# A change to a kernel

A Trainium2 kernel in raw Bass. Each change is traced through the code before it is run; then its result is given, and at the end why.

## The inputs

From the reference program:

~~~python
kernel_name = 'mk_recurrent_d2_jaxref_r8_05c400'
~~~

The reference program's inputs, by name, type and shape:

~~~text
L0_attn_X: float32 [4, 1024, 128]
L0_attn_W_qkv: float32 [128, 3072]
L0_attn_W_out: float32 [1024, 128]
L0_ffn_router_w: float32 [8, 128]
L0_ffn_w_fc: float32 [8, 512, 128]
L0_ffn_w_proj: float32 [8, 128, 512]
L0_ffn_shared_fc: float32 [512, 128]
L0_ffn_shared_proj: float32 [128, 512]
L1_attn_dt: float32 [64]
L1_attn_A: float32 [64]
L1_attn_Bmat: float32 [128, 64]
L1_attn_C: float32 [64, 128]
L1_attn_D: float32 [128]
L1_attn_norm_w: float32 [128]
L1_ffn_w_gate: float32 [352, 128]
L1_ffn_w_up: float32 [352, 128]
L1_ffn_w_down: float32 [128, 352]
~~~

## The kernel

This version passes the check below. Parts that the changes do not touch are left out, as marked.

~~~python
import concourse.bass as bass
from concourse import mybir
from contextlib import ExitStack
F32 = mybir.dt.float32
F32R = mybir.dt.float32r
U32 = mybir.dt.uint32
ALU = mybir.AluOpType
ACT = mybir.ActivationFunctionType
AX = mybir.AxisListType
B, T, D = 4, 1024, 128
NT = B * T
P = 128
TILES = NT // P
TPB = T // P
CH = 512
NCH = NT // CH
H, DH = 16, 64
# ... lines 18 to 25 stand in the diff
S = 64
INNER = 352
IB = [(0, 128), (128, 128), (256, 96)]
BLK = 16
LN_EPS = 1e-5
RMS_EPS = 1e-6
def attention_early(nc, ctx, g):
    sb, pb, sem = g.scope(ctx)
    g.qkv = sb("qkv_raw", [P, PAIRS, 3, 2 * DH], F32)
    g.wout = sb("wout_raw", [P, PAIRS, D], F32)
    g.w_hi = sb("w_hi", [P, 3, 2 * DH], F32R)
    g.w_lo = sb("w_lo", [P, 3, 2 * DH], F32R)
    g.wo = [sb(f"wo{i}", [P, D], F32) for i in range(2)]
# ... lines 39 to 45 stand in the diff
    g.w_staged = sem("w_staged")
    g.wlo_staged = sem("wlo_staged")
    g.add_done = sem("add_done")
def rest_of_w_qkv(nc, g, src):
    nc.gpsimd.tensor_tensor(g.w_lo[:, :, :].rearrange("p c d -> p (c d)"), src,
                            g.w_hi[:, :, :].rearrange("p c d -> p (c d)").bitcast(F32), ALU.subtract).then_inc(g.wlo_staged, 1)
def layer0_norm_and_router(nc, ctx, g):
    sb, pb, sem = g.scope(ctx)
    x_tok = g.x_tok[:, :].rearrange("p (n d) -> p n d", d=D)
    stats = sb("ln_stats", [P, 2, TPB, 6], F32)
    mv = sb("ln_mean_var", [P, B, TPB, 2], F32)
    var_eps = sb("ln_var_eps", [P, B, TPB], F32)
    rstd = sb("ln_rstd", [P, B, TPB], F32)
    mhalf = sb("ln_mhalf", [P, TPB], F32)
    rw_raw = sb("rw_raw", [P, E], F32)
    rw_hi = sb("rw_hi", [P, E], F32R)
    rw_lo = sb("rw_lo", [P, E], F32R)
    logits = sb("logits", [P, TILES, E], F32)
    top = sb("top", [P, TILES, 8], F32)
    top_i = sb("top_i", [P, TILES, 8], U32)
    top_f = sb("top_f", [P, TILES, 2], F32)
    gap = sb("gap", [P, TILES], F32)
    ratio = sb("ratio", [P, TILES], F32)
    total = sb("total", [P, TILES], F32)
    pick = [sb(f"pick{k}", [P, TILES, E], F32) for k in range(2)]
    picks = sb("picks", [P, TILES, E], F32)
    iota8 = sb("iota8", [P, E], F32)
    before = sb("before", [P, P], F32)
    ones = sb("ln_ones", [P, P], F32)
    carry = sb("carry", [P, E, TILES], F32)
    tile_no = sb("tile_no", [P, ROUTED], F32)
    row_no = sb("row_no", [P, 1], F32)
    zeros = sb("zeros", [P, ROUTED * CH * D // P // 4], F32)
    in_tile = sb("in_tile", [P, E, TILES], F32)
    up_to = sb("up_to", [P, E, TILES], F32)
    count = sb("count", [P, E], U32)
    fills = sb("fills", [P, E], F32)
    ends = sb("ends", [P, E], F32)
    starts = sb("starts", [P, E], F32)
    base = sb("base", [P, E, TILES], F32)
    row = sb("row", [P, TILES, E], F32)
    mine = [sb(f"mine{k}", [P, TILES, E], F32) for k in range(2)]
    pos_f = sb("pos_f", [P, 2, TILES], F32)
    past = sb("past", [P, ROUTED, E], F32)
    owner = sb("owner", [P, ROUTED], F32)
# ... lines 91 to 117 left out
    with nc.Block() as block:
        @block.sync
        def _(sp):
# ... lines 121 to 129 left out
            sp.dma_start(g.mask[DH:K2R, :, :], g.inp["mask_d"]).then_inc(g.attn_w_in, 16)
            sp.wait_ge(zeros_done, 1)
            rows = g.rows[:, :].rearrange("(k p n) d -> k p (n d)", k=4, p=P)
            for k in range(4):
                sp.dma_start(rows[k], zeros[:, :]).then_inc(zeroed, 16)
            sp.wait_ge(zeroed, 64)
        @block.gpsimd
        def _(pool):
            nc.gpsimd.memset(mhalf[:, :], -0.5).then_inc(mh_done, 1)
            pool.wait_ge(mh_done, 1)
            for b in range(B):
                pool.wait_ge(var_done, b + 1)
                nc.gpsimd.tensor_tensor(rstd[:, b, :], var_eps[:, b, :], mhalf[:, :], ALU.pow).then_inc(rstd_done, 1)
                if b == 0:
                    nc.gpsimd.memset(ones[:, :], 1.0).then_inc(mh_done, 1)
                    nc.gpsimd.memset(zeros[:, :], 0.0).then_inc(zeros_done, 1)
# ... lines 146 to 148 left out
            for p in range(2):
                for x in range(2):
                    nc.gpsimd.memset(g.K2[p][x][DH:K2R, :].bitcast(F32), 1.0).then_inc(g.add_done, 1)
            pool.wait_ge(g.add_done, 4)
            nc.gpsimd.memset(g.probs[:, :, :], 0.0).then_inc(g.preset, 1)
            nc.gpsimd.memset(g.ones[:, :], 1.0).then_inc(g.preset, 1)
            for x in range(2):
                nc.gpsimd.memset(g.psum_k[1][x][:, :], 1.0).then_inc(g.add_done, 1)
            nc.gpsimd.memset(g.sT[:, :], 0.0).then_inc(g.preset, 1)
            pool.sem_inc(g.add_done, ADD0 - 6)
# ... lines 159 to 172 left out
        def _(v):
# ... lines 174 to 190 left out
            def normalise(b):
                v.wait_ge(rstd_done, b + 1)
                for t in range(TPB):
                    x = x_tok[:, b * TPB + t, :]
                    ins = nc.vector.tensor_scalar(x, x, mv[:, b, t, 0:1], rstd[:, b, t:t + 1], ALU.subtract, ALU.mult)
# ... lines 196 to 199 left out
            def two_largest(b):
                r = tiles(b)
                wide = [P, TPB, E]
                io = iota8[:, :].unsqueeze(1).to_broadcast(wide)
# ... lines 204 to 214 left out
                for k in range(2):
                    ins = nc.vector.tensor_tensor(pick[k][:, r, :], io, top_f[:, r, k:k + 1].to_broadcast(wide), ALU.is_equal)
# ... lines 217 to 241 left out
            step(nc.vector.tensor_tensor(g.weight[:, 1, :], g.weight[:, 0, :], ratio[:, :], ALU.mult))
            v.wait_ge(n_ready, 2)
            step(nc.vector.tensor_copy(in_tile[:, :, :], ps_n[1][:, :].rearrange("p (t e) -> p e t", e=E)))
            step(nc.vector.tensor_tensor_scan(up_to[:, :, :].rearrange("p e t -> p (e t)"), carry[:, :, :].rearrange("p e t -> p (e t)"),
                                              in_tile[:, :, :].rearrange("p e t -> p (e t)"), 0.0, ALU.mult, ALU.add))
# ... lines 247 to 249 left out
            step(nc.vector.tensor_tensor_scan(ends[:, :], ones[:, 0:E], fills[:, :], 0.0, ALU.mult, ALU.add))
            step(nc.vector.tensor_tensor(starts[:, :], ends[:, :], fills[:, :], ALU.subtract))
            step(nc.vector.scalar_tensor_tensor(base[:, :, :], starts[:, :].unsqueeze(2).to_broadcast([P, E, TILES]), float(CH),
                                                up_to[:, :, :], ALU.mult, ALU.add))
# ... lines 254 to 256 left out
            for k in range(2):
                ins = nc.vector.tensor_tensor(mine[k][:, :, :], pick[k][:, :, :], row[:, :, :], ALU.mult)
# ... lines 259 to 263 left out
            step(nc.vector.tensor_tensor(past[:, :, :], tile_no[:, :].unsqueeze(2).to_broadcast([P, ROUTED, E]),
                                         ends[:, :].unsqueeze(1).to_broadcast([P, ROUTED, E]), ALU.is_ge))
            step(nc.vector.tensor_reduce(owner[:, :], past[:, :, :], AX.X, ALU.add))
            step(nc.vector.tensor_scalar(owner[:, :], owner[:, :], float(E - 1), float(P), ALU.min, ALU.mult))
            step(nc.vector.tensor_scalar(g.tile_w[:, :], owner[:, :], row_no[:, 0:1], None, ALU.add))
        @block.tensor
        def _(pe):
# ... lines 271 to 302 left out
            nc.tensor.matmul(ps_n[1][:, :], ones[:, :], ones_of, start=True, stop=True).then_inc(n_ready, 1)
def expert_tiles(nc, ctx, g, routed):
    sb, pb, sem = g.scope(ctx)
# ... lines 306 to 383 left out
    with nc.Block() as block:
# ... lines 385 to 398 left out
        def _(pe):
# ... lines 400 to 406 left out
            def up(i, q):
                s, j = divmod(q, FT)
                if j == 0:
# ... lines 410 to 412 left out
                    elif is_int(i, 0) and s == 0:
# ... lines 414 to 426 left out
            def down(i, q):
                s, j = divmod(q, FT)
                if j == 0:
                    if routed:
                        pe.wait_ge(dnlo_done, i * NS + s + 1)
                    elif is_int(i, 0) and s == 0:
# ... lines 433 to 457 left out
            pe.sem_inc(down_done, NH)
            pe.sem_inc(y_ready, NO)
# ... lines 460 to 476 left out
        def _(act):
            def weights(i, s, part):
# ... lines 479 to 481 left out
                elif not (is_int(i, 0) and s < NW):
# ... lines 483 to 523 left out
            act.sem_inc(relu_done, NZ)
            act.sem_inc(o_done, NO)
# ... lines 526 to 545 left out
        def _(pool):
# ... lines 547 to 560 left out
            def body(i):
                for q in range(NB):
# ... lines 563 to 568 left out
                    nc.gpsimd.tensor_tensor(r2[:, q % NH, :], r[:, q % NZ, :], r[:, q % NZ, :], ALU.mult).then_inc(sq_done, 1)
# ... lines 570 to 573 left out
            pool.sem_inc(sq_done, NZ)
# ... lines 575 to 581 left out
        def _(v):
# ... lines 583 to 590 left out
            def square(i, q):
                v.wait_ge(relu_done, NZ + i * NB + q + 1)
                v.wait_ge(lo_done, i * NB + q + 1)
                nc.vector.tensor_tensor(r2[:, q % NH, :], r[:, q % NZ, :], r[:, q % NZ, :], ALU.mult).then_inc(sq_done, 1)
# ... lines 595 to 610 left out
                        continue
                    if j == 0 and tile(i, s + 1):
                        tokens(*tile(i, s + 1))
                    if j == 1 and tile(i, s + 1):
                        rest(*tile(i, s + 1), 0)
                    if j == 1 and tile(i, s - 3):
                        token_rows(*tile(i, s - 3))
                    if j == 2 and not (is_int(i, 0) and s == 0):
                        rest(i, s, 1)
            v.sem_inc(lo_done, NH)
            if routed:
                v.sem_inc(y_done, 1)
                tokens(0, 0)
            else:
                v.sem_inc(sq_done, NZ)
            rest(0, 0, 0)
            rest(0, 0, 1)
            turns(v, body)
            for q in range(NB - SPLIT, NB):
                low(LAST, q)
            if routed:
                for s in range(NS - 3, NS):
                    token_rows(LAST, s)
                return
            gate = g.gate[:, :].rearrange("p (t d) -> p t d", d=D)
            for b in range(B):
                v.wait_ge(y_ready, NO + b + 1)
                for k in range(2):
                    v.wait_ge(y_in[b][k], TPB * 16)
                    for t in range(b * TPB, (b + 1) * TPB):
                        other = ps_2[:, t % TPB * P:(t % TPB + 1) * P] if k == 0 else gate[:, t, :]
                        ins = nc.vector.scalar_tensor_tensor(gate[:, t, :], y[k][:, t, :], g.weight[:, k, t:t + 1], other, ALU.mult, ALU.add)
                    ins.then_inc((sum_step, sum_done)[k], 1)
                    if k == 0:
                        v.wait_ge(sum_step, b + 1)
def layer0_attention(nc, ctx, g):
    sb, pb, sem = g.scope(ctx)
    N = B * PAIRS
    KT = T // P
    STEPS = 2 * KT
    CK = 2 * STEPS
    SCALE = DH ** -0.5
    HALVES = 16
    PER_STEP = HALVES // KT
    EARLY = 2
# ... lines 656 to 661 stand in the diff
    Q1 = [[sb(f"Q1_{p}{x}", [P, T], F32R) for x in range(2)] for p in range(2)]
    Q2 = [[sb(f"Q2_{p}{x}", [K2R, T], F32R) for x in range(2)] for p in range(2)]
    K1 = [[sb(f"K1_{p}{x}", [P, T], F32R) for x in range(2)] for p in range(2)]
    vT = sb("vT", [P, T], F32)
    V = [sb(f"V{p}", [P, KT, 2 * DH], F32) for p in range(2)]
    rden = sb("rden", [P, CH], F32)
    attn = sb("attn", [P, CH], F32)
    mxh = sb("mxh", [P, NM, 2], F32)
    mx = sb("mx", [P, NM], F32)
    warm = sb("warm", [P, 1], F32)
    x_rows = sb("x_rows", [P, D], F32)
    at_rows = sb("at_rows", [P, 2, 1], U32)
    ps_s = [pb(f"ps_s{i}", [P, CH]) for i in range(2)]
    ps_m = [pb(f"ps_m{i}", [P, CH]) for i in range(2)]
    ps_v = [pb(f"ps_v{i}", [P, CH]) for i in range(2)]
    ps_x = [pb(f"ps_x{i}", [P, CH]) for i in range(2)]
    s_ready = sem("s_ready")
    p_done = sem("p_done")
    pv_done = sem("pv_done")
    m_ready = sem("m_ready")
    m_done = sem("m_done")
    mx_done = sem("mx_done")
    q2_done = sem("q2_done")
    x_ready = sem("x_ready")
    hi_done = sem("qk_hi_done")
    k_copied = sem("k_copied")
    q_copied = sem("q_copied")
    xa_done = sem("xa_done")
    xv_done = sem("xv_done")
# ... lines 691 to 698 stand in the diff
    DVE_AT = {1: ["K0"], 2: ["K1"], 3: ["rec1 0", "rec1 1"], 4: ["Q0"], 5: ["rec1 2", "rec1 3"], 6: ["attn1"],
              7: ["max1"], 8: ["out1"], 9: ["Q1"], 11: ["rec0 0", "rec0 1"], 12: ["rec0 2", "rec0 3"], 13: ["attn0"],
              15: ["max0", "out0"]}
    LAST = ["den1", "out1"]
    PLACE = {name: i for i, (name, _, _) in enumerate(LIST)}
    STEP = {t: [name for name, step, _ in LIST if step == t] for t in range(STEPS)}
    READER = {name: r for name, _, r in LIST}
    PER = {c: sum(r == c for r in READER.values()) for c in "av"}
    AHEAD = {c: sum(READER[n] == c for n in FIRST) for c in "av"}
    READ = {"a": xa_done, "v": xv_done}
    def nth(n, name):
        if n is N:
            return N * len(LIST) + len(FIRST) + LAST.index(name) + 1
        return FIRST.index(name) + 1 if n is None else n * len(LIST) + len(FIRST) + PLACE[name] + 1
    def reads(n, name):
        c = READER[name]
        if n is None:
            return sum(READER[k] == c for k in FIRST[:FIRST.index(name) + 1])
        if n is N:
            return N * PER[c] + AHEAD[c] + LAST.index(name) + 1
        return n * PER[c] + AHEAD[c] + sum(r == c for _, _, r in LIST[:PLACE[name] + 1])
    def rounded(n, name):
        names = FIRST if n is None else [k for k, _, _ in LIST]
        upto = sum(k[0] in "KQ" for k in names[:names.index(name) + 1])
        return upto if n is None else n * 4 + 4 + upto
    def bank(n, name):
        u = FIRST.index(name) + 1 if n is None else len(FIRST) + 1 + PLACE[name]
        return ps_x[u % 2]
    def added(t):
        hf, kt = divmod(t, KT)
        return hf * ADDS + 2 * max(kt, 1)
    def half_rows(t):
        unit, at = divmod(t + KT + EARLY, KT)
        return unit, range(at * PER_STEP, (at + 1) * PER_STEP)
    def pairs(eng):
        with eng.Fori(0, N // 2) as i:
            for par in range(2):
                yield i * 2 + par, par
    with nc.Block() as block:
        @block.sync
        def _(sp):
            def copies(n, par):
                for name in ("K0", "K1", "Q0", "Q1"):
                    sp.wait_ge(hi_done, rounded(n, name))
                    cols = slice(int(name[1]) * CH, (int(name[1]) + 1) * CH)
                    if n is None and name == "K1":
                        sp.wait_ge(k_copied, COPIED // 2)
                    for x in range(2):
                        if name[0] == "K":
                            sp.dma_start(K1[par][x][DH:P, cols].bitcast(F32), K1[par][x][0:DH, cols].bitcast(F32)).then_inc(k_copied, 16)
                        else:
                            sp.dma_start(Q2[par][x][0:DH, cols].bitcast(F32), Q1[par][x][0:DH, cols].bitcast(F32)).then_inc(q_copied, 16)
            copies(None, 0)
            for n, par in pairs(sp):
                copies(n, 1 - par)
            sp.wait_ge(k_copied, COPIED * (N + 1))
            sp.wait_ge(q_copied, COPIED * (N + 1))
        @block.tensor
        def _(pe):
            def other(n, par, name, b):
                o = bank(n, name)
                if n is None:
                    i = FIRST.index(name)
                    if i >= 2:
                        pe.wait_ge(READ[READER[FIRST[i - 2]]], reads(n, FIRST[i - 2]))
                elif n is N:
                    pe.wait_ge(xa_done, N * PER["a"] + AHEAD["a"])
                    pe.wait_ge(xv_done, N * PER["v"] + AHEAD["v"])
                elif PLACE[name] >= 2:
                    before = LIST[PLACE[name] - 2][0]
                    pe.wait_ge(READ[READER[before]], reads(n, before))
                elif name == "K0":
                    pe.wait_ge(xv_done, n * PER["v"] + AHEAD["v"])
                else:
                    pe.wait_ge(xa_done, n * PER["a"] + AHEAD["a"])
                if name[0] in "KQ" or name in ("V0", "V1"):
                    c = "QKV".index(name[0])
                    tok = bass.ds(b * T + int(name[1]) * CH, CH)
                    if name == "K0":
                        pe.wait_ge(w_staged, 1 if n is None else n + 2)
                        pe.wait_ge(wlo_staged, 1 if n is None else n + 2)
                    nc.tensor.matmul(o[:, :], w_hi[:, c, :], g.xh[:, tok], start=True, stop=False)
                    nc.tensor.matmul(o[:, :], w_hi[:, c, :], g.xl[:, tok], start=False, stop=False)
                    ins = nc.tensor.matmul(o[:, :], w_lo[:, c, :], g.xh[:, tok], start=False, stop=True)
                elif name in ("VT0", "VT1"):
                    pe.wait_ge(xa_done, reads(n, "V" + name[2]))
                    for t in range(CH // P):
                        col = int(name[2]) * CH + t * P
                        ins = nc.tensor.transpose(o[:, t * P:(t + 1) * P], vT[:, col:col + P], g.ident[:, :])
                elif name in ("max0", "max1"):
                    unit = 0 if n is None else n * 2 + (1 if name == "max1" else 2)
                    pe.wait_ge(mx_done, unit + 1)
                    ins = nc.tensor.matmul(o[DH:K2R, 0:P], mx[:, :], g.ident[:, :], start=True, stop=True)
                elif name in ("den0", "den1"):
                    hf = int(name[3])
                    pe.wait_ge(add_done, ADD0 + n * 2 * ADDS + (0 if hf else ADDS))
                    for x in range(2):
                        rows = slice(x * DH, (x + 1) * DH)
                        ins = nc.tensor.matmul(o[rows, :], ones[:, :], psum_k[hf][x][:, :], start=True, stop=True)
                else:
                    hf = int(name[3])
                    pe.wait_ge(attn_done, n * 2 + (1 if hf else 2))
                    ins = nc.tensor.matmul(o[:, :], wo[1 - par if hf else par][:, :], attn[:, :], start=True, stop=True)
                ins.then_inc(x_ready, 1)
            def half_row(unit, i, par, hf):
                x, t, kh = i // 4 % 2, i % 4, i // 8
                if not (isinstance(unit, int) and unit * HALVES + i < 2):
                    pe.wait_ge(m_done, unit * HALVES + i - 1)
# ... lines 807 to 817 stand in the diff
            pe.wait_ge(preset, 3)
            for name in FIRST:
                other(None, 0, name, 0)
                for i in FIRST_HALVES.get(name, ()):
                    if i == 0:
                        pe.wait_ge(xv_done, reads(None, "Q0"))
                        pe.wait_ge(k_copied, COPIED // 2)
                    if i == HALVES // 2:
                        pe.wait_ge(xv_done, reads(None, "K1"))
                        pe.wait_ge(k_copied, COPIED)
                    half_row(0, i, 0, 0)
# ... lines 829 to 835 stand in the diff
                    hf, kt = divmod(t, KT)
                    keys, qs = slice(kt * P, (kt + 1) * P), slice(hf * CH, (hf + 1) * CH)
                    if t == 0:
                        pe.wait_ge(q_copied, COPIED * (n + 1))
                    if kt == 0:
                        pe.wait_ge(q2_done, n * 4 + 2 * hf + 2)
                    if t == KT - EARLY:
                        pe.wait_ge(xv_done, reads(n, "Q0"))
                        pe.wait_ge(k_copied, COPIED * (n + 2))
                    if t == STEPS - EARLY:
                        pe.wait_ge(xv_done, reads(n, "Q1"))
                    unit, halves = half_rows(t)
                    for x in range(2):
                        if t:
                            pe.wait_ge(p_done, n * CK + 2 * t + x - 1)
                        nc.tensor.matmul(ps_s[x][:, :], K1[par][x][:, keys], Q1[par][x][:, qs], start=True, stop=False)
                        nc.tensor.matmul(ps_s[x][:, :], K2[par][x][:, keys], Q2[par][x][:, qs],
# ... lines 853 to 864 stand in the diff
        def _(act):
            def stage(n, par):
                nc.scalar.activation(wo[1 - par][:, :], wout[:, bass.ds((n + 1) % PAIRS, 1), :].rearrange("p a d -> p (a d)"), ACT.Copy)
                nc.scalar.activation(w_hi[:, :, :].rearrange("p c d -> p (c d)"),
                                     qkv[:, bass.ds((n + 2) % PAIRS, 1), :, :].rearrange("p a c d -> p (a c d)"),
                                     ACT.Copy).then_inc(w_staged, 1)
            def read(n, name, par):
                if READER[name] == "v" and name[0] not in "KQ":
                    return
                o = bank(n, name)
                act.wait_ge(x_ready, nth(n, name))
                if name[0] in "KQ":
                    cols = slice(int(name[1]) * CH, (int(name[1]) + 1) * CH)
                    for x in range(2):
                        rows = o[x * DH:(x + 1) * DH, :]
                        ins = nc.scalar.activation((K1 if name[0] == "K" else Q1)[par][x][0:DH, cols], rows, ACT.Copy)
                    ins.then_inc(hi_done, 1)
                elif name in ("V0", "V1"):
                    cols = slice(int(name[1]) * CH, (int(name[1]) + 1) * CH)
                    nc.scalar.activation(vT[:, cols], o[:, :], ACT.Copy).then_inc(xa_done, 1)
                elif name in ("VT0", "VT1"):
                    half = int(name[2])
                    tiles = V[par][:, 4 * half:4 * half + 4, :].rearrange("p t d -> p (t d)")
                    nc.scalar.activation(tiles, o[:, :], ACT.Copy).then_inc(xa_done, 1)
            act.wait_ge(preset, 3)
            nc.scalar.activation(warm[:, :], ones[:, 0:1], ACT.Exp)
            for name in FIRST:
                read(None, name, 0)
                if name == "V1":
                    nc.scalar.activation(w_hi[:, :, :], qkv[:, 1, :, :], ACT.Copy).then_inc(w_staged, 1)
            for n, par in pairs(act):
                for t in range(STEPS):
                    for x in range(2):
# ... lines 898 to 908 stand in the diff
                    if t == 12:
# ... lines 910 to 915 stand in the diff
                nc.gpsimd.tensor_copy(x_rows[:, :], g.x_tok[:, bass.ds(n * D, D)]).then_inc(picked, 1)
                nc.gpsimd.tensor_copy(at_rows[:, :, :], g.pos[:, :, bass.ds(n, 1)]).then_inc(picked, 1)
            def scatter(k):
                nc.gpsimd.indirect_dma_start(g.rows[:, :], bass.IndirectOffsetOnAxis(ap=at_rows[:, k, 0:1], axis=0),
                                             x_rows[:, :], None).then_inc(scattered, 16)
            pick(0)
            for n, par in pairs(pool):
                for t in range(STEPS):
                    hf, kt = divmod(t, KT)
                    if t == 1:
                        pool.wait_ge(picked, n * 2 + 2)
                    if kt == 1:
                        pool.wait_ge(x_ready, nth(n, "den1") if hf else nth(n, "den0") - len(LIST))
                    if kt:
                        for x in range(2):
                            k = 2 * t + x
                            pool.wait_ge(p_done, n * CK + k + 1)
                            if kt > 1:
                                pool.wait_ge(add_done, ADD0 + n * 2 * ADDS + hf * ADDS + 2 * (kt - 2) + x + 1)
                            acc = psum_k[hf][x][:, :]
                            nc.gpsimd.tensor_tensor(acc, probs[:, (k - 2) % NPR, :] if kt == 1 else acc,
                                                    probs[:, k % NPR, :], ALU.add).then_inc(add_done, 1)
                    if kt == 1:
                        scatter(hf)
                    if t == 12:
                        pool.wait_ge(w_staged, n + 3)
                        rest_of_w_qkv(nc, g, qkv[:, bass.ds((n + 2) % PAIRS, 1), :, :].rearrange("p a c d -> p (a c d)"))
                pool.wait_ge(scattered, (n + 1) * 2 * 16)
                pick((n + 1) % TILES)
            pool.wait_ge(scattered, 2 * TILES * 16)
        @block.vector
        def _(v):
            def half_max(unit, i):
                v.wait_ge(m_ready, unit * HALVES + i + 1)
                if i == 0 and not (isinstance(unit, int) and unit == 0):
                    v.wait_ge(mx_done, unit)
                nc.vector.tensor_reduce(mxh[:, i % 8, i // 8:i // 8 + 1], ps_m[i % 2][:, :], AX.X, ALU.max).then_inc(m_done, 1)
                if i == HALVES - 1:
                    v.wait_ge(m_done, unit * HALVES + HALVES)
                    nc.vector.tensor_reduce(mx[:, :], mxh[:, :, :], AX.X, ALU.max).then_inc(mx_done, 1)
            def inverse(n, hf, part):
                name = f"den{hf}"
                cols = slice(part * P, (part + 1) * P)
                v.wait_ge(x_ready, nth(n, name))
                ins = nc.vector.reciprocal(rden[:, cols], bank(n, name)[:, cols])
                if part == PARTS - 1:
                    ins.then_inc(xv_done, 1)
            def normalise(n, hf):
                v.wait_ge(xv_done, reads(n, f"den{hf}"))
                if hf == 0:
                    v.wait_ge(pv_done, n * CK + CK // 2)
                nc.vector.tensor_tensor(attn[:, :], ps_v[hf][:, :], rden[:, :], ALU.mult).then_inc(attn_done, 1)
            def read(n, name, par):
                if READER[name] != "v":
                    return
                o = bank(n, name)
                if name[0] in "KQ":
                    v.wait_ge(hi_done, rounded(n, name))
                    cols = slice(int(name[1]) * CH, (int(name[1]) + 1) * CH)
                    for x in range(2):
                        hi = K1 if name[0] == "K" else Q1
                        low = K2[par][x][0:DH, cols] if name[0] == "K" else Q1[par][x][DH:P, cols]
                        ins = nc.vector.tensor_tensor(low, o[x * DH:(x + 1) * DH, :], hi[par][x][0:DH, cols].bitcast(F32), ALU.subtract)
                    ins.then_inc(xv_done, 1)
                elif name[:3] == "max":
                    hf = int(name[3])
                    v.wait_ge(x_ready, nth(n, name))
                    for x in range(2):
# ... lines 984 to 990 stand in the diff
                else:
                    unit = n * 2 + (B * PAIRS * 2 - 1 if name == "out1" else 0)
                    v.wait_ge(x_ready, nth(n, name))
                    pair = unit // 2 % N
                    tok = bass.ds(pair // PAIRS * T + int(name[3]) * CH, CH)
                    nc.vector.tensor_tensor(g.sT[:, tok], o[:, :], g.sT[:, tok], ALU.add).then_inc(xv_done, 1)
            v.wait_ge(w_in, 48)
            for name in FIRST:
                read(None, name, 0)
                for i in FIRST_HALVES.get(name, ()):
                    half_max(0, i)
            for i in range(EARLY * PER_STEP):
                half_max(1, i)
            for n, par in pairs(v):
                for t in range(STEPS):
                    for what in DVE_AT.get(t, []):
                        if what[:3] == "rec":
                            inverse(n, int(what[3]), int(what[5]))
                        elif what[:4] == "attn":
                            normalise(n, int(what[4]))
                        else:
                            read(n, what, 1 - par)
                    unit, halves = half_rows(t)
                    for i in halves:
                        half_max(n * 2 + unit, i)
            for part in range(PARTS):
                inverse(N, 1, part)
            normalise(N, 1)
            read(N, "out1", 0)
QS = 7
MAGIC = 1.5 * 2.0 ** 22
def quantise(nc, v, q_step, base, streams):
    n = len(streams)
    for k in range(QS):
        for i, (x, s, rs, val, m) in enumerate(streams):
            p, nb, _ = x.shape
            wide = [p, nb, BLK]
            if k:
                v.wait_ge(q_step, base + (k - 1) * n + i + 1)
            if k == 0:
                ins = nc.vector.tensor_reduce(s, x, AX.X, ALU.max, apply_absolute_value=True)
            elif k == 1:
                ins = nc.vector.tensor_scalar(s, s, 1.0 / 6.0, 1e-12, ALU.mult, ALU.max)
            elif k == 2:
                ins = nc.vector.reciprocal(rs, s)
            elif k == 3:
                ins = nc.vector.scalar_tensor_tensor(val, x, 1.0 - 2.0 ** -23, rs.unsqueeze(2).to_broadcast(wide), ALU.mult, ALU.mult)
            elif k == 4:
                ins = nc.vector.tensor_scalar(m.bitcast(U32), val.bitcast(U32), 0x7F800000, None, ALU.bitwise_and)
            elif k == 5:
                ins = nc.vector.tensor_scalar(m, m, 1.0, MAGIC, ALU.max, ALU.mult)
# ... lines 1042 to 1044 left out
def layer1(nc, ctx, g):
    sb, pb, sem = g.scope(ctx)
# ... lines 1047 to 1178 left out
    with nc.Block() as block:
# ... lines 1180 to 1196 left out
        def _(pool):
            def scaled(out, q, n):
# ... lines 1199 to 1202 left out
                return nc.gpsimd.tensor_tensor(out, val[:, :, :], s[:, :].unsqueeze(2).to_broadcast([P, nb, BLK]), ALU.mult)
            def inverses(b):
# ... lines 1205 to 1211 left out
                nc.gpsimd.tensor_tensor(m, v, r, ALU.mult).then_inc(rstd_step, 1)
                pool.wait_ge(rstd_step, 5 * b + 2)
                nc.gpsimd.tensor_tensor(m, m, r, ALU.mult).then_inc(rstd_step, 1)
# ... lines 1215 to 1218 left out
            def hidden(c, half):
                for t in range(half * HT, (half + 1) * HT):
                    pool.wait_ge(sg_done, c * TC + t + 1)
                    nc.gpsimd.tensor_tensor(h[:, bass.ds(c % 2, 1), t, :].rearrange("p a i -> p (a i)"),
                                            sg[:, t % 2, :], up[:, t % 2, :], ALU.mult).then_inc(h_done, 1)
# ... lines 1224 to 1347 left out
        def _(v):
# ... lines 1349 to 1354 left out
            v.sem_inc(stored, 1)
# ... lines 1356 to 1358 left out
            def decays():
# ... lines 1360 to 1363 left out
                step(nc.vector.tensor_tensor(decay[:, :], acol[:, :], dts[:, :], ALU.mult))
                step(nc.vector.tensor_scalar(decay[:, :], decay[:, :], -1.0, None, ALU.mult))
                v.sem_inc(dts_done, 1)
            def moments(b):
# ... lines 1368 to 1373 left out
                step(nc.vector.tensor_tensor(gate, (ps_a, ps_b)[b % 2][:, :], gate, ALU.mult))
# ... lines 1375 to 1383 left out
            def normalise(b):
                v.wait_ge(rstd_step, 5 * b + 1)
                for t in range(TPB):
                    i = b * TPB + t
                    ins = nc.vector.tensor_scalar(xn[:, i, :], x1[:, i, :], mv[:, b % 2, t, 0:1], rstd[:, b % 2, t:t + 1],
                                                  ALU.subtract, ALU.mult)
# ... lines 1390 to 1392 left out
            def states_of(q):
                v.wait_ge(a_done, 1)
                v.wait_ge(ud_done, 2 * q + 2)
                nc.vector.tensor_tensor_scan(states[:, q, :], decay[:, 0:1].to_broadcast([P, T]), ud[:, q, :], 0.0,
                                             ALU.mult, ALU.add).then_inc(scan_done, 1)
# ... lines 1398 to 1437 left out
            def gated(c):
                if first(c):
                    v.wait_ge(y_done, NCH // 2)
                elif isinstance(c, int):
# ... lines 1442 to 1445 left out
                nc.vector.tensor_tensor(pr2[:, :], g.sT[:, bass.ds(c * CH, CH)], g1[:, :], ALU.mult).then_inc(pr2_done, 1)
# ... lines 1447 to 1450 left out
        def _(pe):
# ... lines 1452 to 1527 left out
            def body(c):
# ... lines 1529 to 1536 left out
                elif no_result(c):
# ... lines 1538 to 1563 left out
        def sb(name, shape, dt):
            return ctx.enter_context(nc.sbuf_tensor(name, shape, dt))
        def pb(name, shape):
            return ctx.enter_context(nc.psum_tensor(name, shape, F32))
        def sem(name):
            return ctx.enter_context(nc.semaphore(name))
        return sb, pb, sem
def program(nc, args, out):
    g = Shared(nc)
    g.inp = args
    g.out = out
    g.rows = nc.dram_tensor("rows", (ROUTED * CH, D), F32, kind="Internal").ap()
    g.results = nc.dram_tensor("results", (ROUTED * CH, D), F32, kind="Internal").ap()
    with ExitStack() as ctx:
        sb, pb, sem = g.scope(ctx)
        g.ident = sb("ident", [P, P], F32)
        g.x_tok = sb("x_tok", [P, NT], F32)
        g.gate = g.x_tok
        g.sT = sb("sT", [P, NT], F32)
        with ExitStack() as layer0:
            sb0, _, _ = g.scope(layer0)
            g.xh = sb0("xh", [P, NT], F32R)
            g.xl = sb0("xl", [P, NT], F32R)
            g.weight = sb0("weight", [P, 2, TILES], F32)
            g.pos = sb0("pos", [P, 2, TILES], U32)
            g.tile_w = sb0("tile_w", [P, ROUTED], U32)
            with ExitStack() as early:
                attention_early(nc, early, g)
                with ExitStack() as stage:
                    layer0_norm_and_router(nc, stage, g)
                with ExitStack() as stage:
                    layer0_attention(nc, stage, g)
            with ExitStack() as stage:
                expert_tiles(nc, stage, g, True)
            with ExitStack() as stage:
                expert_tiles(nc, stage, g, False)
        with ExitStack() as stage:
            layer1(nc, stage, g)
def layouts(np, a):
    c = np.ascontiguousarray
    def both(fc, proj):
        n = fc.shape[0]
        up = fc.transpose(0, 2, 1)
        dn = proj.transpose(0, 2, 1).reshape(n, FT, P, D).transpose(0, 2, 1, 3).reshape(n, P, FF)
        return c(np.concatenate([up, dn], axis=2).reshape(n * P, 2 * FF))
# ... lines 1609 to 1615 stand in the diff
    return {
        "X": c(a["L0_attn_X"]),
        "ident_d": np.eye(P, dtype=np.float32),
        "iota8_d": c(np.broadcast_to(np.arange(E, dtype=np.float32), (P, E))),
        "router_wT": c(a["L0_ffn_router_w"].T),
        "before_d": np.triu(np.ones((P, P), np.float32), 1),
        "carry_d": carry,
        "tile_no_d": c(np.broadcast_to(np.arange(ROUTED, dtype=np.float32), (P, ROUTED))),
        "row_no_d": np.arange(P, dtype=np.float32).reshape(P, 1),
        "experts_d": both(a["L0_ffn_w_fc"], a["L0_ffn_w_proj"]),
# ... lines 1626 to 1632 stand in the diff
        "C_d": c(np.concatenate([a["L1_attn_C"]] * 2)),
        "D_d": c(a["L1_attn_D"].reshape(D, 1)),
        "norm_w_d": c(a["L1_attn_norm_w"].reshape(D, 1)),
        "w_gate_d": c(a["L1_ffn_w_gate"]),
        "w_up_d": c(a["L1_ffn_w_up"]),
        "w_down_d": c(a["L1_ffn_w_down"]),
    }
def kernel(**inputs):
    import numpy as np
    import concourse.bacc as bacc
    from concourse.bass_utils import run_bass_kernel_spmd as run
    nc = bacc.Bacc("TRN2", target_bir_lowering=False, num_devices=1)
    arrays, args = {}, {}
    for name, value in layouts(np, {k: np.asarray(v) for k, v in inputs.items()}).items():
        arrays[f"in_{name}"] = value
        args[name] = nc.dram_tensor(f"in_{name}", value.shape, mybir.dt.from_np(value.dtype), kind="ExternalInput").ap()
    out = nc.dram_tensor("out_x", (B, T, D), F32, kind="ExternalOutput").ap()
    program(nc, args, out)
    r = run(nc, [arrays], core_ids=[0])
    return r.results[0]["out_x"]
~~~

## The check

Each version is built for the chip and then run in the instruction-level simulator with its race detector on. The run must end, and the outputs must be finite and agree with the reference within bounds. A version can fail by a data race, a semaphore race, a deadlock, NaN or inf, wrong values, a read of memory that it has not written, or a refusal by the build. The simulator fills memory that was never written with NaN and refuses most reads of bytes that still belong to an earlier tile. The race detector takes semaphore waits and drains, with what follows from them, as order. Queue order serves between TensorE's matmuls and transposes, except in the row-tile case below; on another engine it does not order a compute instruction's write after an earlier compute instruction's read, whatever the distance. It also counts as data races, when nothing orders them, two engines on one PSUM bank and 32-partition quadrant, reads included; two matmuls from different row tiles of one tiling mode into one bank and quadrant; and two Pool instructions in which different Q7 cores both read or both write the same 16 partitions, the cores being counted from each operand's start partition. A wait on an engine's compute instruction covers its earlier compute instructions. Most reads of SBUF or PSUM bytes last written under another tensor's name are refused, padding included.

## Change 1, to the kernel above

~~~diff
--- before.py
+++ after.py
@@ -18,8 +18,8 @@
 PAIRS = H // 2
 NM = 8
 K2R = DH + NM
-NPR = 8
-ADD0 = 8
+NPR = 16
+ADD0 = 16
 E, FF = 8, 512
 ROUTED = -(-(2 * NT // CH + E - 1) // 4) * 4
 FT = FF // P
@@ -39,7 +39,7 @@
     g.K2 = [[sb(f"K2_{p}{x}", [K2R, T], F32R) for x in range(2)] for p in range(2)]
     g.probs = sb("probs", [P, NPR, CH], F32)
     g.psum_k = [[sb(f"psum_k{h}{x}", [P, CH], F32) for x in range(2)] for h in range(2)]
-    g.mask = sb("mask", [K2R, 2, CH], F32)
+    g.mask = sb("mask", [K2R, 2, 4], F32)
     g.ones = sb("ones", [P, DH], F32)
     g.attn_w_in = sem("attn_w_in")
     g.preset = sem("preset")
@@ -656,6 +656,8 @@
     COPIED = 4 * 16
     PARTS = 4
     ADDS = 2 * (KT - 1)
+    GROUP = 4
+    RING = NPR // 2
     qkv, wout, w_hi, w_lo, wo = g.qkv, g.wout, g.w_hi, g.w_lo, g.wo
     K2, probs, psum_k, mask, ones = g.K2, g.probs, g.psum_k, g.mask, g.ones
     w_in, preset, w_staged, wlo_staged, add_done = g.attn_w_in, g.preset, g.w_staged, g.wlo_staged, g.add_done
@@ -691,8 +693,8 @@
     picked = sem("picked")
     scattered = sem("scattered")
     attn_done = sem("attn_done")
-    LIST = [("K0", 0, "v"), ("K1", 1, "v"), ("den1", 2, "v"), ("Q0", 3, "v"), ("max1", 6, "v"), ("out1", 7, "v"),
-            ("Q1", 8, "v"), ("V0", 9, "a"), ("den0", 10, "v"), ("V1", 11, "a"), ("VT0", 13, "a"), ("max0", 14, "v"),
+    LIST = [("K0", 0, "v"), ("K1", 1, "v"), ("den1", 1, "v"), ("Q0", 3, "v"), ("max1", 6, "v"), ("out1", 7, "v"),
+            ("Q1", 8, "v"), ("V0", 9, "a"), ("den0", 9, "v"), ("V1", 11, "a"), ("VT0", 13, "a"), ("max0", 14, "v"),
             ("out0", 14, "v"), ("VT1", 15, "a")]
     FIRST = ["K0", "Q0", "K1", "Q1", "V0", "V1", "VT0", "max0", "VT1"]
     FIRST_HALVES = {"K1": range(0, 2), "Q1": range(2, 6), "V0": range(6, 10), "V1": range(10, 13), "VT0": range(13, HALVES)}
@@ -807,11 +809,12 @@
                 q = hf * CH + t * P
                 nc.tensor.matmul(ps_m[i % 2][:, :], Q1[par][x][:, q:q + P], K1[par][x][:, kh * CH:(kh + 1) * CH],
                                  start=True, stop=True).then_inc(m_ready, 1)
-            def values(n, par, t):
+            def values(n, par, t, unseen=True):
                 hf, kt = divmod(t, KT)
                 for x in range(2):
                     k = 2 * t + x
-                    pe.wait_ge(p_done, n * CK + k + 1)
+                    if unseen:
+                        pe.wait_ge(p_done, n * CK + k + 1)
                     rows = slice(x * DH, (x + 1) * DH)
                     nc.tensor.matmul(ps_v[hf][rows, :], V[par][:, kt, rows], probs[:, k % NPR, :],
                                      start=kt == 0, stop=kt == KT - 1).then_inc(pv_done, 1)
@@ -829,7 +832,8 @@
             for i in range(EARLY * PER_STEP):
                 half_row(1, i, 0, 1)
             for x in range(2):
-                nc.tensor.matmul(ps_v[1][x * DH:(x + 1) * DH, :], ones[:, :], probs[:, x, :], start=True, stop=True)
+                nc.tensor.matmul(ps_v[1][x * DH:(x + 1) * DH, :], ones[:, :], probs[:, x, :], start=True, stop=False)
+            pe.wait_ge(preset, 4)
             for n, par in pairs(pe):
                 b = (n + 1) // PAIRS % B
                 for t in range(STEPS):
@@ -853,12 +857,19 @@
                                          start=False, stop=True).then_inc(s_ready, 1)
                         half_row(n * 2 + unit, halves[x], par if unit == 1 else 1 - par, unit % 2)
                     for name in STEP[t]:
-                        other(n, par, name, b)
-                    if t >= 3 and t % 2:
-                        values(n, par, t - 3)
-                        values(n, par, t - 2)
-                values(n, par, STEPS - 2)
-                values(n, par, STEPS - 1)
+                        if name[:3] != "den":
+                            other(n, par, name, b)
+                    if t == 1:
+                        for k in range(STEPS - GROUP, STEPS):
+                            values(n - 1, 1 - par, k, False)
+                    elif t % GROUP == 1:
+                        for k in range(t - 1 - GROUP, t - 1):
+                            values(n, par, k)
+                    for name in STEP[t]:
+                        if name[:3] == "den":
+                            other(n, par, name, b)
+            for k in range(STEPS - GROUP, STEPS):
+                values(N - 1, 1, k)
             for name in LAST:
                 other(N, 0, name, 0)
         @block.scalar
@@ -898,11 +909,10 @@
                         k = 2 * t + x
                         act.wait_ge(s_ready, n * CK + k + 1)
                         if x == 0:
-                            if t >= 4:
-                                act.wait_ge(add_done, ADD0 + n * 2 * ADDS + added(t - 4))
-                                act.wait_ge(pv_done, n * CK + 2 * (t - 4) + 2)
+                            if t >= RING:
+                                act.wait_ge(add_done, ADD0 + n * 2 * ADDS + added(t - RING))
                             else:
-                                act.wait_ge(add_done, ADD0 + n * 2 * ADDS + added(t + STEPS - 4) - 2 * ADDS)
+                                act.wait_ge(add_done, ADD0 + n * 2 * ADDS + added(t + STEPS - RING) - 2 * ADDS)
                         nc.scalar.activation(probs[:, k % NPR, :], ps_s[x][:, :], ACT.Exp, scale=SCALE).then_inc(p_done, 1)
                     for name in STEP[t]:
                         read(n, name, 1 - par)
@@ -910,6 +920,7 @@
                         stage(n, par)
         @block.gpsimd
         def _(pool):
+            nc.gpsimd.memset(V[1][:, :, :], 0.0).then_inc(preset, 1)
             pool.wait_ge(w_staged, 2)
             rest_of_w_qkv(nc, g, qkv[:, 1, :, :].rearrange("p c d -> p (c d)"))
             def pick(n):
@@ -984,7 +995,7 @@
                         ins = nc.vector.tensor_tensor(
                             Q2[1 - par if hf else par][x][DH:K2R, hf * CH:(hf + 1) * CH].rearrange("p (j q) -> p j q", j=4),
                             o[DH:K2R, 0:P].unsqueeze(1).to_broadcast([NM, 4, P]),
-                            mask[DH:K2R, x, :].rearrange("p (j q) -> p j q", j=4), ALU.mult)
+                            mask[DH:K2R, x, :].unsqueeze(2).to_broadcast([NM, 4, P]), ALU.mult)
                         ins.then_inc(q2_done, 1)
                     v.wait_ge(q2_done, 2 if n is None else n * 4 + (4 if hf else 6))
                     v.sem_inc(xv_done, 1)
@@ -1609,7 +1620,7 @@
     wq = a["L0_attn_W_qkv"].reshape(D, PAIRS, 2 * DH, 3)
     carry = np.ones((P, E, TILES), np.float32)
     carry[:, :, 0] = 0.0
-    mask = np.zeros((2, 8, 4, P), np.float32)
+    mask = np.zeros((2, 8, 4), np.float32)
     for x in range(2):
         for j in range(4):
             mask[x, 4 * x + j, j] = -1.0
@@ -1626,7 +1637,7 @@
         "shared_d": both(a["L0_ffn_shared_fc"][None], a["L0_ffn_shared_proj"][None]),
         "qkv_d": c(wq.transpose(0, 1, 3, 2)),
         "wout_d": c(a["L0_attn_W_out"].reshape(PAIRS, P, D).transpose(1, 0, 2)),
-        "mask_d": c(mask.transpose(1, 0, 2, 3).reshape(8, 2, CH)),
+        "mask_d": c(mask.transpose(1, 0, 2)),
         "dt_d": c(np.tile(a["L1_attn_dt"], 2).reshape(P, 1)),
         "A_d": c(np.tile(a["L1_attn_A"], 2).reshape(P, 1)),
         "Bmat_d": c(a["L1_attn_Bmat"]),
~~~

### Trace

1. Hunks in order.
 - NPR and ADD0 go from 8 to 16, touching `probs` slots and the `add_done` base.
 - `g.mask` shrinks to [72,2,4].
 - GROUP=4 and RING=8 are new.
 - LIST moves den1 to step 1 and den0 to step 9.
 - `values` gains `unseen`, which makes the `p_done` wait optional.
 - The seed of `ps_v[1]` gets stop=False, and `preset` is waited for at 4.
 - The PE loop calls `values` in groups of four, with the last group in the next trip, and issues den after them.
 - ACT loses its `pv_done` wait and takes RING distances.
 - Pool memsets `V[1]`.
 - The mask product broadcasts; the host mask and its DMA source shrink.

2. Space. The attention stage, in bytes per partition:
 - ident 512, x_tok and sT 32768, xh and xl 32768, weight/pos/tile_w 608: 66656.
 - qkv 12288, wout 4096, w_hi and w_lo 3072, wo 1024, K2 16384, probs 32768, psum_k 8192, mask 32, ones 256: 144768.
 - Q1, Q2, K1 49152, vT 4096, V 8192, rden and attn 4096: 210304.
 - The small tensors (mxh, mx, warm, x_rows, at_rows) add about 670, giving about 210976.

 The Trainium skill's SBUF page gives about 208 KiB usable on trn2, 212992 bytes, so some 2000 remain. The mask reduction is what makes it fit: with 4096 for the mask it would be over. The printed router tensors add about 30 KB to 144768, well below the limit; lines 91 to 117 are left out.

3. Loop sizes. KT=8, STEPS=16, CK=32, N=32, ADDS=14. Step t writes slots 2(t mod 8)+x, so a slot is reused after eight steps. PE calls values 0..3 at t=5, 4..7 at t=9, 8..11 at t=13, and 12..15 at t=1 of the next trip.

4. Is the removed `pv_done` wait on ACT missed? ACT at t=8 overwrites the slots of step 0. It waits for `s_ready` of step 8, whose matmul stands after the t=5 group on PE. At t=12 it needs values 4, issued at t=9. At t=0 of the next trip it needs values 8, issued at t=13. At t=4 it needs values 12, issued at t=1. At t=7 it needs 15, also from t=1. Matmuls complete in program order, so `act.wait_ge(s_ready, n * CK + k + 1)` closes every case.

5. Pool's reads of the same slots. At t=8, `added(0)`=2 covers both kt=1 adds, which read steps 0 and 1. At t=15, `added(7)`=14. At t=0, `added(8)`-28=-12, so n=1 waits for 16+28-12=32, which is both adds of step 9 in trip 0. At n=0 the value is 4, and the start level is 6 memsets plus `ADD0 - 6`=10, giving 16. At n=0, t=7 it asks for 16. All are met and none is too low.

6. Does the t=1 group read unfinished probs? It has no wait of its own, but the scores of t=1 have just waited for `p_done` n*32+1 and n*32+2. Those cover every exponential of trip n-1.

7. First trip. `values(n - 1, 1 - par, k, False)` with par=0 reads V[1] and slots 8..15. The slots are zero from `memset(g.probs...)` with the new NPR, and ACT first reaches slot 8 at t=4. V[1] is zeroed under its own name and PE waits for `preset` 4. The three earlier increments come from the previous block, so a wait for 3 still means those three. kt is 4..7, so start=False. The bits of `ps_v[1]` were set by the seed over both row halves, and the result is zero. psum_k[1] is 1.0, so the reciprocal is finite and out1 adds zero.

8. Can ACT's write of V[1] (VT0, trip 0, t=13) race with the Pool memset? ACT waits for `x_ready` of VT0, which PE issues after its wait for `preset` 4. Ordered. Later, VT0 at t=13 overwrites V[1-par], whose last reads were at t=1; the same wait orders it. V written at step 15 is read at t=5 of the next trip behind a later `p_done`.

9. `pv_done` now has eight extra counts at each point. DVE's `v.wait_ge(pv_done, n * CK + CK // 2)` asks for n*32+16, but values 7 complete only at n*32+24. So this wait no longer proves that `ps_v[0]` is whole. However, DVE has already run `inverse(n, 0, ...)`, which waits for `x_ready` of den0. At t=9 den0 is issued after values 4..7, so that wait covers them. For hf=1, den1 at t=1 follows values 12..15 likewise. All increments of `pv_done` come from PE in order, so no semaphore race arises.

10. Overwriting the accumulators. `ps_v[0]` restarts at t=5 of the next trip, after out0 at t=14 waited for `attn_done` n*2+2. `ps_v[1]` restarts at t=13, after out1 at t=7 waited for n*2+1. Neither group touches the bank that DVE is reading.

11. Issue order against PLACE. STEP[1] is K1, den1 and STEP[9] is V0, den0. Deferring den keeps that order, so `nth` and `bank` match. den1 takes K0's bank after `xv_done` for K0. DVE reads K0 at its step 1 before that step's maxima, and ACT rounds K0 at the end of step 0: no cycle. den0 takes Q1's bank, waiting for Q1's read at DVE step 9, which needs only ACT's step 8.

12. den1's `add_done` wait needs Pool's adds for step 15 of the previous trip, which depend only on past exponentials. den0 needs adds through step 7. Pool reuses psum_k[1] at t=9 after den1, and psum_k[0] at t=1 after the earlier den0. No deadlock.

13. The count for den1 against Q0: DVE does Q0 at 4 and finishes den1 at 5, so `reads(den1)` can be met by Q0's increment. max1 reuses den1's bank but also waits for `mx_done`, produced by half 15 at DVE step 5 after the last reciprocal. Closed by that wait.

14. Mask. The host shape (2,8,4) transposed is (8,2,4), matching `g.mask[DH:K2R, :, :]`. [8,4] unsqueezed and broadcast to [8,4,128] gives the former values. Both inputs start at partition 64, with only one from PSUM: legal.

15. Tail. `values(N - 1, 1, k)` waits for each `p_done` up to 1024, then den1 and out1 run; V[1] belongs to trip 31. Complete.

16. No fault stands. The riskiest access is DVE's read of `ps_v[0]` behind a weakened `pv_done` count, closed by `v.wait_ge(x_ready, nth(n, name))` in `inverse`. The remaining doubt is the 2 KB space margin. The forecast is a pass.

Verdict before the run: it passes the check (chance of passing: 87 in 100).

### Result

The version failed with a data race.

~~~text
PsumBankConflict: PSUM bank conflict (core 0): PE WRITE(ps_s0) and the earlier Activation READ(ps_s0) both use PSUM bank 0, partitions 0-31, and nothing orders them: the earlier instruction is Activation instruction #66 and engine PE is only synchronized with Activation instructions through #65.
Prior Instruction I-1981 : ACT Activation wait:S[add_done]>=R[Activation_tmp_1978] out=[dt.float32@probs_set+7168:[[8192, 128], [1, 512]]] in=[dt.float32@ps_s0_set:[[512, 128], [1, 512]], 0, 0.125, 0] func=ActivationFunctionType.Exp  update:S[p_done]++1
Current Instruction I-1221 :  PE Matmult wait:S[q2_done]>=R[PE_tmp_1218] out=[dt.float32@ps_s0_set:[[512, 128], [1, 512]]] in=[dt.float32r@Q1_10_set:[[1024, 128], [1, 512]], dt.float32r@K1_10_set:[[1024, 128], [1, 128]]] start_tensor_calc=True stop_tensor_calc=False tile_size=(128, 128) tile_position=(0, 0) 
~~~

## Trying a fix

The message names PE's write of `ps_s0` from `Q1_10` and `K1_10`: par=1, x=0, carrying the `q2_done` wait, so t=0 of trip 1. The earlier access is Activation #66, the exponential into `probs+7168`, slot 14: k=30, step 15 of trip 0. PE knows Activation only through #65, because `pe.wait_ge(p_done, n * CK + 2 * t + x - 1)` last asked for 30 and `if t:` skips t=0. Formerly `values(n, par, STEPS - 1)` waited for count 32 at the trip's end. The change moved that group to t=1, after the t=0 scores, and dropped its waits. The repair must supply the previous trip's count before either t=0 score. The score loop is the place, since both banks are rewritten there; for n=0 the count must stay nonnegative.

~~~diff
--- before.py
+++ after.py
@@ -851,6 +851,5 @@
                     unit, halves = half_rows(t)
                     for x in range(2):
-                        if t:
-                            pe.wait_ge(p_done, n * CK + 2 * t + x - 1)
+                        pe.wait_ge(p_done, n * CK + max(2 * t + x - 1, 0))
                         nc.tensor.matmul(ps_s[x][:, :], K1[par][x][:, keys], Q1[par][x][:, qs], start=True, stop=False)
                         nc.tensor.matmul(ps_s[x][:, :], K2[par][x][:, keys], Q2[par][x][:, qs],
~~~

At t=0 both scores now wait for n*32, every exponential of the previous trip, so `ps_s[0]` and `ps_s[1]` are free. Later steps keep their counts, and trip 0 asks for 0. The step 15 exponentials need no PE work of the next trip, so no cycle arises. The deferred group at t=1 is covered too. No space is added. The remaining risk is a second fault among the deferred values or left-out lines. Chance of passing: 88 in 100.

The patched version passed the check.

The run confirms that no race or deadlock remains in the check; the patched version was not run on a chip. The patch cures the fault with slightly more order than needed: the x=0 score needs n*32-1 but waits for n*32, giving up its overlap with k=31. The `Q1_10` operand without offset also rules out t=8. Trip 1 is likely, not printed.

## Why change 1 failed

The message and the Trainium skill's PSUM page give the rule: two engines on one bank and quadrant need order, reads included. Before the change the last `values` group of each trip supplied it for the next trip's first scores, in both `ps_s` banks. The page reports `PSUM_COLLISION` and wrong reads on overlap, so on a chip the results can be wrong.

The trace in hindsight. No step asked what the scores of t=0 wait for; step 4 used only their `s_ready`. It followed `probs` slots after the removed `pv_done` wait, and step 10 followed `ps_v`, but `ps_s` was never followed across the trip boundary.

Step 6 came nearest. It correctly found that the scores of t=1 wait for n*32+1 and n*32+2 and so protect the moved values. It did not ask what the scores one step earlier wait for.

The removed lines `values(n, par, STEPS - 2)` and `values(n, par, STEPS - 1)` carried waits for n*32+29 to n*32+32, and no step listed what else relied on them. The `q_copied` and `q2_done` waits at t=0 require no completion of k=30 or k=31.

Step 16 therefore ranked a closed `ps_v[0]` read as the main risk and missed an open bank. The slot and `add_done` numbers of steps 4 and 5 recount correctly. Step 8 names a wrong point at its end: what ACT writes to V at step 15 (VT1, tiles 4 to 7) is first read by the group at t=9, not t=5; that group also waits for a later `p_done`, so its conclusion holds.

To carry over. When a block with semaphore waits moves across a loop boundary, list every later instruction that relied on those waits, and recompute the highest value awaited before the next trip's first write to each PSUM bank, above all where that write skips its own wait.
